# A change to a kernel

A Trainium2 kernel in raw Bass. Each change is traced through the code before it is run; then its result is given, and at the end why.

## The inputs

From the reference program:

~~~python
kernel_name = 'mk_flamingo_gated_d4_seqx_r4_4b5ea9'
~~~

The reference program's inputs, by name, type and shape:

~~~text
x: float32 [4, 512, 256]
ctx_1024: float32 [4, 64, 256]
mask_BxS_ff1: float32 [4, 512]
mask_BxS2_ik0: int32 [4, 64]
g_xattn: float32 [4]
g_ffn: float32 [4]
L0_xattn_Wf: float32 [256, 256]
L0_xattn_Wh: float32 [256, 256]
L0_xattn_b_att: float32 [256]
L0_xattn_v: float32 [256]
L0_xattn_W_ih0: float32 [1024, 512]
L0_xattn_W_hh0: float32 [1024, 256]
L0_xattn_b_ih0: float32 [1024]
L0_xattn_b_hh0: float32 [1024]
L0_xattn_W_ih1: float32 [1024, 256]
L0_xattn_W_hh1: float32 [1024, 256]
L0_xattn_b_ih1: float32 [1024]
L0_xattn_b_hh1: float32 [1024]
L0_ffn_w1: float32 [8, 256, 1024]
L0_ffn_b1: float32 [8, 1024]
L0_ffn_w2: float32 [8, 1024, 256]
L0_ffn_b2: float32 [8, 256]
L0_ffn_wr: float32 [256, 8]
L0_ffn_br: float32 [8]
L1_xattn_Wq_c: float32 [256, 256]
L1_xattn_bq_c: float32 [256]
L1_xattn_Wk_s: float32 [256, 256]
L1_xattn_bk_s: float32 [256]
L1_xattn_Wv_s: float32 [256, 256]
L1_xattn_bv_s: float32 [256]
L1_xattn_Wq_s: float32 [256, 256]
L1_xattn_bq_s: float32 [256]
L1_xattn_Wk_c: float32 [256, 256]
L1_xattn_bk_c: float32 [256]
L1_xattn_Wv_c: float32 [256, 256]
L1_xattn_bv_c: float32 [256]
L1_xattn_Wg: float32 [256, 512]
L1_xattn_bg: float32 [256]
L1_ffn_router_w: float32 [256, 8]
L1_ffn_w1: float32 [8, 256, 512]
L1_ffn_w3: float32 [8, 256, 512]
L1_ffn_w2: float32 [8, 512, 256]
L2_xattn_Ws: float32 [256, 256]
L2_xattn_W: float32 [256, 256]
L2_xattn_w: float32 [256, 1]
L2_xattn_b: float32 [1, 256]
L2_xattn_Wcw: float32 [1, 256]
L2_xattn_bcw: float32 [1]
L2_xattn_Wcb: float32 [1, 256]
L2_xattn_bcb: float32 [1]
L2_ffn_Wr: float32 [256, 8]
L2_ffn_br: float32 [8]
L2_ffn_W1: float32 [8, 256, 1024]
L2_ffn_b1: float32 [8, 1024]
L2_ffn_W2: float32 [8, 1024, 256]
L2_ffn_b2: float32 [8, 256]
L3_xattn_Wq: float32 [1024, 256]
L3_xattn_Wk: float32 [1024, 256]
L3_xattn_Wv: float32 [1024, 256]
L3_xattn_Wo: float32 [256, 1024]
L3_xattn_bo: float32 [256]
L3_ffn_rhs: float32 [256, 256]
~~~

## The kernel

This version passes the check below. Parts that the changes do not touch are left out, as marked.

~~~python
from contextlib import ExitStack
import concourse.bass as bass
from concourse import mybir
from concourse.alu_op_type import AluOpType as ALU
F32, BF16, F16, I32 = mybir.dt.float32, mybir.dt.bfloat16, mybir.dt.float16, mybir.dt.int32
ACT = mybir.ActivationFunctionType
AX = mybir.AxisListType
P = 128
B, S, C, D = 4, 512, 64, 256
N = B * S
K = D // P
E = 8
FW = 1024
# ... lines 14 to 16 left out
NG = 4 * D // P
QT = S // P
EPS = 1e-5
# ... lines 20 to 25 stand in the diff
WIDTH = dict(b_att=K, v=K, b_ih0=NG, b_hh0=NG, b_ih1=NG, b_hh1=NG, f0_b1=E * FW // P, f0_b2=E * K, f0_br=E,
             f2_b1=E * FW // P, f2_b2=E * K, f2_br=E, bq_c=K, bk_s=K, bv_s=K, bq_s=K, bk_c=K, bv_c=K, bg=K,
             ab=K, aw=K, wcw=K, wcb=K, bcw=1, bcb=1, bo=K, gx=4, gf=4)
VCOL, at = {}, 0
for name in VECS:
    VCOL[name] = at
    at += WIDTH[name]
NVEC = at
CONSTS = dict(ident=P, ones=P, mean=P, diag_b=B, before=E * E, upto=E * E, interp=S)
# ... lines 35 to 39 left out
class Line:
    def __init__(self, sem, steps):
        self.sem, self.n = sem, len(steps)
        self.pos = {s: i + 1 for i, s in enumerate(steps)}
        assert len(self.pos) == self.n
    def after(self, step, it=0):
        return self.sem, it * self.n + (self.pos[step] + 1)
    def before(self, it):
        return self.sem, it * self.n + 1
def build(nc, dram, out):
    ctx = ExitStack()
    with ctx:
        def sb(name, shape, dt=F32):
            return ctx.enter_context(nc.sbuf_tensor(name, shape, dt))
        def sem(name):
            return ctx.enter_context(nc.semaphore(name))
        def line(name, *steps):
            every_line[name.rsplit("_", 1)[1]].append(Line(sem(name), steps))
            return every_line[name.rsplit("_", 1)[1]][-1]
# ... lines 59 to 62 left out
        xT = sb("xT", [P, K, N])
        nT = sb("nT", [P, K, N])
        big = sb("big", [P, 2, 8192])
        wbuf = sb("wbuf", [P, 2, 4096])
        hist_h = sb("hist_h", [P, K, B, S + 1])
        hist_s = sb("hist_s", [P, K, B, S + 1])
        nb = sb("nb", [P, K, S])
        sq = sb("sq", [P, K, S])
        rstd = sb("rstd", [P, S])
        cst = sb("cst", [P, NCONST])
        vec = sb("vec", [P, NVEC])
# ... lines 74 to 79 stand in the diff
        def v_(name, i=0, n=1):
            return vec[:, VCOL[name] + i:VCOL[name] + i + n]
        ident, ones, mean_w = const("ident"), const("ones"), const("mean")
        def cols(t, off, shape, dt=F32):
            n = 1
            for s in shape:
                n *= s
            words = n * (2 if dt in (BF16, F16) else 4) // 4
            a = t[:, off:off + words]
            if dt != F32:
                a = a.bitcast(dt)
            if len(shape) == 2:
                a = a.rearrange("p (a b) -> p a b", a=shape[0])
            elif len(shape) == 3:
                a = a.rearrange("p (a b c) -> p a b c", a=shape[0], b=shape[1])
            return a
# ... lines 96 to 99 left out
        bigA, bigB, wflat = big[:, 0, :], big[:, 1, :], flat(wbuf)
        fh, fs, fn = flat(hist_h), flat(hist_s), flat(nT)
# ... lines 102 to 105 left out
        LN_PE, LN_ACT, LN_DVE = ("mean", "var"), ("squared", "std"), ("centered", "var_eps", "rstd", "normed")
        def ln_pe(pe, L, it, c):
# ... lines 108 to 110 left out
            pe.wait_ge(*L["act"].after("squared", it))
# ... lines 112 to 114 left out
        def ln_act(act, L, it):
            act.wait_ge(*L["dve"].after("centered", it))
            nc.scalar.activation(sq[:, :, :], nb[:, :, :], ACT.Square).then_inc(L["act"].sem, 1)
            act.wait_ge(*L["dve"].after("var_eps", it))
            nc.scalar.activation(rstd[:, :], rstd[:, :], ACT.Sqrt).then_inc(L["act"].sem, 1)
        def ln_dve(dve, L, it, c):
# ... lines 121 to 125 left out
            dve.wait_ge(*L["act"].after("std", it))
            nc.vector.reciprocal(rstd[:, :], rstd[:, :]).then_inc(L["dve"].sem, 1)
            dve.wait_ge(*L["dve"].after("rstd", it))
            nc.vector.tensor_tensor(nb[:, :, :], nb[:, :, :], over(rstd[:, :], K), ALU.mult).then_inc(L["dve"].sem, 1)
        def lines(name, **steps):
            return {e: line(f"{name}_{e}", *steps[e]) for e in steps}
        def finished(eng, L, iters=1):
            for e in L:
                eng.wait_ge(*L[e].before(iters))
# ... lines 135 to 142 left out
        whh = cols(wflat, 0, (2, K, 4 * D), F16)
        gat = cols(wflat, 2048, (2, 2, 4 * D), F16)
        wh = cols(wflat, 4096, (2, K, D), F16)
# ... lines 146 to 148 left out
        SLOT = {g: n for n, g in enumerate(sum(GROUPS.values(), ()))}
# ... lines 150 to 153 left out
        hp = sb("hp", [P, K, 2 * B], F16)
        def setup_sp(sp):
            sp.dma_start(vec[:, :], dram["vec"]).then_inc(in_small, 16)
# ... lines 157 to 159 left out
            sp.dma_start(xT[:, :, :], dram["xT"]).then_inc(in_x, 16)
            for dst, n in ((w_f, "w_f"), (w_at32, "w_at"), (w_x, "w_x"), (w_hh32, "w_hh"), (w_h32, "w_h")):
                sp.dma_start(dst, dram[n]).then_inc(in_rec, 16)
# ... lines 163 to 169 stand in the diff
            for a in range(K):
                for k in range(K):
                    i = nc.tensor.matmul(bank[a][:, 0:B * C], w_f[:, k, a * P:(a + 1) * P], ctxT[:, k, :],
# ... lines 173 to 180 left out
        def setup_act(act):
            act.wait_ge(in_small, 32)
            nc.scalar.activation(tgx[:, :], v_("gx", 0, 4), ACT.Tanh).then_inc(SU["act"].sem, 1)
            nc.scalar.activation(tgf[:, :], v_("gf", 0, 4), ACT.Tanh).then_inc(SU["act"].sem, 1)
            for a in range(K):
                act.wait_ge(*SU["pe"].after(f"fproj{a}"))
                nc.scalar.activation(fproj[:, a, :], bank[a][:, 0:B * C], ACT.Identity,
                                     bias=v_("b_att", a)).then_inc(SU["act"].sem, 1)
            for j in range(2):
                for u in range(2):
                    act.wait_ge(*SU["pe"].after(f"g{2 * j + u}"))
                    src, dst = bank[2 + 2 * j + u], g32[:, j, u * 512:(u + 1) * 512]
# ... lines 193 to 198 left out
        def setup_dve(dve):
            L = SU["dve"]
            dve.wait_ge(in_small, 32)
            nc.vector.tensor_tensor(b0[:, :], v_("b_ih0", 0, NG), v_("b_hh0", 0, NG), ALU.add).then_inc(L.sem, 1)
            nc.vector.tensor_tensor(b1[:, :], v_("b_ih1", 0, NG), v_("b_hh1", 0, NG), ALU.add).then_inc(L.sem, 1)
            nc.vector.tensor_copy(vrep[:, :, :], bcast(v_("v", 0, K), 32)).then_inc(L.sem, 1)
# ... lines 205 to 216 left out
            for n, src, dst in (("whh", w_hh32, whh), ("wh", w_h32, wh), ("gat", g32, gat)):
                if n == "gat":
                    dve.wait_ge(*SU["act"].after("g3"))
                else:
                    dve.wait_ge(*L.after("half_h"))
                nc.vector.tensor_copy(dst[:, 0], src).then_inc(L.sem, 1)
                dve.wait_ge(*L.after(f"{n}0"))
                nc.vector.tensor_tensor(src, src, dst[:, 0], ALU.subtract).then_inc(L.sem, 1)
# ... lines 225 to 230 stand in the diff
            pe.wait_ge(in_x, 16)
            pe.wait_ge(in_small, 32)
            finished(pe, {"act": SU["act"]})
            with pe.Fori(0, B) as c:
                pe.wait_ge(*XP["act"].before(c))
                pe.wait_ge(*XP["dve"].before(c))
# ... lines 237 to 245 left out
        def xproj_act(act):
            act.wait_ge(*SU["dve"].after("done"))
            with act.Fori(0, B) as c:
                ln_act(act, XP, c)
                for g in range(NG):
                    act.wait_ge(*XP["pe"].after(f"g{g}", c))
                    src, scale = bank[2 + g % 4][:, :], GS if g in (4, 5) else GS / 2
                    nc.scalar.activation(xp_hi[:, SLOT[g], bass.ds(c, 1), :].rearrange("p a s -> p (a s)"), src,
                                         ACT.Identity, bias=b0[:, g:g + 1], scale=scale).then_inc(XP["act"].sem, 1)
                    if g >= 2:
                        act.wait_ge(*XP["dve"].after(f"lo{g - 2}", c))
                    else:
                        act.wait_ge(*XP["pe"].after("var", c))
                    nc.scalar.activation(sq[:, g % 2, :], src, ACT.Identity, bias=b0[:, g:g + 1],
                                         scale=scale).then_inc(XP["act"].sem, 1)
        def xproj_dve(dve):
            dve.wait_ge(in_x, 16)
            with dve.Fori(0, B) as c:
                dve.wait_ge(*XP["pe"].before(c))
                ln_dve(dve, XP, c, c)
                for g in range(NG):
                    dve.wait_ge(*XP["act"].after(f"x{g}", c))
                    hi, lo = (t[:, SLOT[g], bass.ds(c, 1), :].rearrange("p a s -> p (a s)") for t in (xp_hi, xp_lo))
# ... lines 269 to 288 left out
        R = lines("rec", pool=("xp", "hist_h", "hist_s"), pe=("query0", "query1", "scores", "gates_f", "gates_ig", "gates_o"),
# ... lines 290 to 303 left out
        def rec_pe(pe):
# ... lines 305 to 307 left out
            with pe.Fori(0, S) as t:
                for lo in range(2):
                    pe.wait_ge(*R["dve"].after("h_lo" if lo else "h_hi", t))
                    for a in range(K):
                        pairs = [(k, part) for k in range(K) for part in range(2 - lo)]
# ... lines 313 to 367 left out
        def rec_act(act):
            nc.scalar.preload_act_table(ACT.Exp)
            with act.Fori(0, S) as t:
# ... lines 371 to 376 left out
                for u, (name, dst) in enumerate((("f", t_f), ("ig", t_ig), ("o", t_o))):
                    act.wait_ge(*R["pe"].after(f"gates_{name}", t))
                    n = len(GROUPS[name])
                    nc.scalar.activation(dst[:, :, :].rearrange("p g b -> p (g b)"), bank[3 + u][:, 0:n * B], ACT.Tanh,
                                         scale=1 / GS).then_inc(R["act"].sem, 1)
# ... lines 382 to 431 left out
        L2 = lines("lstm2", pe=tuple(f"g{g}" for g in range(NG)), act=(*(f"t{g}" for g in range(NG)), "tanh_c"),
# ... lines 433 to 453 left out
        def lstm2_act(act):
            rec_finished(act)
            with act.Fori(0, B) as c:
                act.wait_ge(*L2["dve"].before(c))
                for g in range(NG):
                    act.wait_ge(*L2["pe"].after(f"g{g}", c))
                    nc.scalar.activation(t2[:, g, :], bank[g % 4][:, :], ACT.Tanh, bias=b1[:, g:g + 1],
                                         scale=1.0 if g in (4, 5) else 0.5).then_inc(L2["act"].sem, 1)
                act.wait_ge(*L2["dve"].after("c", c))
                nc.scalar.activation(tc2, fc2, ACT.Tanh, scale=0.5).then_inc(L2["act"].sem, 1)
        def lstm2_dve(dve):
# ... lines 465 to 471 left out
            with dve.Fori(0, B) as c:
                s0 = hist_s[:, :, bass.ds(c, 1), 1:S + 1].rearrange("p k a s -> p k (a s)")
                dve.wait_ge(*L2["act"].after("t7", c))
                nc.vector.scalar_tensor_tensor(fc2, t2[:, 2:4, :], 1.0, s0, ALU.add, ALU.mult).then_inc(L2["dve"].sem, 1)
                nc.vector.scalar_tensor_tensor(ig2, t2[:, 0:2, :], 1.0, t2[:, 4:6, :], ALU.add,
                                               ALU.mult).then_inc(L2["dve"].sem, 1)
                dve.wait_ge(*L2["dve"].after("ig", c))
                nc.vector.scalar_tensor_tensor(fc2, fc2, 0.5, ig2, ALU.mult, ALU.add).then_inc(L2["dve"].sem, 1)
                dve.wait_ge(*L2["act"].after("tanh_c", c))
                nc.vector.scalar_tensor_tensor(ig2, t2[:, 6:8, :], 1.0, tc2, ALU.add, ALU.mult).then_inc(L2["dve"].sem, 1)
                dve.wait_ge(*L2["dve"].after("h", c))
                for k in range(K):
                    xs = xT[:, k, bass.ds(c * S, S)]
                    nc.vector.scalar_tensor_tensor(xs, ig2[:, k, :], tgh[:, 0:1], xs, ALU.mult,
                                                   ALU.add).then_inc(L2["dve"].sem, 1)
        wr = sb("wr", [P, K, E])
        T = N // P
# ... lines 489 to 491 left out
        m0, m1 = sb("m0", [P, T, E]), sb("m1", [P, T, E])
        r0, r1 = sb("r0", [P, T]), sb("r1", [P, T])
# ... lines 494 to 500 stand in the diff
        pair0, pair1 = cols(bigA, 2048, (T, E * E)), cols(bigA, 3072, (T, E * E))
        fo = sb("fo", [P, K, S])
        RANKED = ("gt", "equal", "tie", "pairs", "rank")
        SOFTMAX = ("max", "shift", "sum", "rsum", "probs")
        BEST2 = ("first", "second", "p1", "p2", "s1", "s2")
        ROUTE = [(*SOFTMAX, *RANKED, *BEST2, "s12", "rs12", "share", "gates"),
                 (*RANKED, *BEST2, "diff", "denom", "w1", "w2", "g1", "g2", "gates"),
                 (*SOFTMAX, *RANKED, "cum_in", "cum", "low", "first", "keep", "gates")]
# ... lines 509 to 531 stand in the diff
            def route_sp(sp):
                finished(sp, prev, prev_iters)
                sp.dma_start(wr[:, :, :], dram[f"f{n}_wr"]).then_inc(in_wr, 16)
                for half in range(2):
                    load_weights(sp, half, half)
                sp.wait_ge(*RT["act"].after("gT3"))
                sp.dma_start(gate_dram[n], gT).then_inc(out_gate, 16)
                sp.wait_ge(out_gate, 16 * (n + 1))
                for half in range(2):
                    load_gates(sp, half, half)
# ... lines 542 to 552 stand in the diff
                with pe.Fori(0, B) as c:
                    pe.wait_ge(*LR["dve"].before(c))
                    ln_pe(pe, LR, c, c)
                    pe.wait_ge(*LR["dve"].after("normed", c))
                    for q in range(QT):
                        for k in range(K):
                            i = nc.tensor.matmul(bank[2][:, q * E:(q + 1) * E], nb[:, k, q * P:(q + 1) * P], wr[:, k, :],
                                                 start=k == 0, stop=k == K - 1)
                    i.then_inc(LR["pe"].sem, 1)
# ... lines 562 to 566 left out
            def route_act(act):
# ... lines 568 to 579 left out
                    nc.scalar.activation(gT[:, b * S:(b + 1) * S], bank[3 + b][0:E, :], ACT.Copy).then_inc(RT["act"].sem, 1)
            def route_dve(dve):
                finished(dve, prev, prev_iters)
# ... lines 583 to 589 stand in the diff
                    if n == 1:
                        i = nc.vector.tensor_copy(dst, src)
                    else:
                        i = nc.vector.tensor_tensor(dst, src, over(v_(f"f{n}_br", 0, E), QT), ALU.add)
                    i.then_inc(LR["dve"].sem, 1)
                dve.wait_ge(*LR["dve"].before(B))
                L = RT["dve"]
                rank_by = lg
                if n != 1:
                    nc.vector.tensor_reduce(r0[:, :], lg[:, :, :], AX.X, ALU.max).then_inc(L.sem, 1)
                    dve.wait_ge(*L.after("max"))
                    nc.vector.tensor_tensor(lg[:, :, :], lg[:, :, :], bcast(r0[:, :], E), ALU.subtract).then_inc(L.sem, 1)
                    dve.wait_ge(*RT["act"].after("exp"))
                    nc.vector.tensor_reduce(r0[:, :], gates[:, :, :], AX.X, ALU.add).then_inc(L.sem, 1)
# ... lines 604 to 620 left out
                dve.wait_ge(*L.after("pairs"))
                nc.vector.tensor_reduce(rank[:, :, :], p0, AX.X, ALU.add).then_inc(L.sem, 1)
                dve.wait_ge(*L.after("rank"))
                if n == 2:
                    nc.vector.tensor_tensor(p0, p0, j_of, ALU.mult).then_inc(L.sem, 1)
                    dve.wait_ge(*L.after("cum_in"))
                    nc.vector.tensor_reduce(m0[:, :, :], p0, AX.X, ALU.add).then_inc(L.sem, 1)
# ... lines 628 to 641 left out
                nc.vector.tensor_reduce(r0[:, :], pair0[:, :, 0:E], AX.X, ALU.add).then_inc(L.sem, 1)
                nc.vector.tensor_reduce(r1[:, :], pair1[:, :, 0:E], AX.X, ALU.add).then_inc(L.sem, 1)
# ... lines 644 to 653 left out
                nc.vector.tensor_tensor(r1[:, :], r1[:, :], r0[:, :], ALU.subtract).then_inc(L.sem, 1)
# ... lines 655 to 659 left out
                nc.vector.tensor_tensor(r1[:, :], r1[:, :], r0[:, :], ALU.mult).then_inc(L.sem, 1)
                dve.wait_ge(*L.after("w2"))
                nc.vector.tensor_tensor(m0[:, :, :], m0[:, :, :], bcast(r0[:, :], E), ALU.mult).then_inc(L.sem, 1)
# ... lines 663 to 699 stand in the diff
                with act.Fori(0, E) as ex_:
# ... lines 701 to 747 stand in the diff
        w_g = cols(bigB, 3072, (2 * K, D))
        ctxb = sb("ctxb", [P, K, 2 * C])
        qcT, kcT = cols(bigA, 0, (K, S)), cols(bigA, 1024, (K, S))
        c2s, s2c = cols(bigA, 2048, (K, S)), cols(bigA, 3072, (K, S))
        vc = cols(bigA, 4096, (QT, D))
        gate1, mix = cols(bigA, 5120, (K, S)), cols(bigA, 6144, (K, S))
        ksT, qsT = cols(fh, 0, (K, C)), cols(fh, 128, (K, C))
        vs = fh[0:C, 256:512]
        s1 = cols(fh, 512, (QT, C))
        s2 = fh[0:C, 1024:1536]
        s1T = fh[0:C, 1536:2048]
# ... lines 759 to 886 left out
        def x1_dve(dve):
            L = X1["dve"]
            finished(dve, F0, E * B)
            nc.vector.tensor_scalar(bgh[:, :], v_("bg", 0, K), 0.5, None, ALU.mult).then_inc(X1C.sem, 1)
            nc.vector.tensor_scalar(tg1h[:, :], tgx[:, 1:2], 0.5, None, ALU.mult).then_inc(X1C.sem, 1)
            with dve.Fori(0, B) as c:
                dve.wait_ge(*X1["pe"].before(c))
                nc.vector.tensor_copy(ctxb[:, :, 0:C], ctxT[:, :, bass.ds(c * C, C)]).then_inc(L.sem, 1)
# ... lines 895 to 897 left out
                nc.vector.tensor_reduce(mx1[:, :], sc, AX.X, ALU.max).then_inc(L.sem, 1)
                dve.wait_ge(*X1["pe"].after("s2", c))
                nc.vector.tensor_reduce(mx2[0:C, :], bank[4][0:C, :], AX.X, ALU.max).then_inc(L.sem, 1)
                dve.wait_ge(*L.after("mx2", c))
                nc.vector.tensor_scalar(mx2[0:C, :], mx2[0:C, :], -SC1, None, ALU.mult).then_inc(L.sem, 1)
                nc.vector.tensor_tensor(s1, sc, bcast(mx1[:, :], C), ALU.subtract).then_inc(L.sem, 1)
                dve.wait_ge(*X1["act"].after("e1", c))
                nc.vector.tensor_reduce(sum1[:, :], s1, AX.X, ALU.add).then_inc(L.sem, 1)
# ... lines 906 to 920 left out
                nc.vector.tensor_tensor(mix, c2s, s2c, ALU.subtract).then_inc(L.sem, 1)
# ... lines 922 to 924 left out
                dve.wait_ge(*L.after("prod", c))
                nc.vector.scalar_tensor_tensor(mix, s2c, 2.0, mix, ALU.mult, ALU.add).then_inc(L.sem, 1)
                dve.wait_ge(*L.after("mix", c))
# ... lines 928 to 934 stand in the diff
        mask_i = cols(bigB, 1024, (1, B * C))[:, 0, :].bitcast(I32)
        mask = bigB[:, 1280:1536]
        wcr = cols(bigB, 1536, (2, K * P))
# ... lines 938 to 941 left out
        h2 = [cols(bigA, i * 1024, (K, S)) for i in range(NH2)]
        r2 = cols(bigA, 4096, (NR2, S))
        rhoT = bigA[0:C, 5632:6144]
        rho = cols(bigA, 6144, (QT, C))
# ... lines 946 to 949 left out
        ws = sb("ws", [P, 2, QT])
# ... lines 951 to 961 left out
        def x2_pe(pe):
            finished(pe, F1, E * B)
            pe.wait_ge(in_x2, 48)
            pe.wait_ge(*X2S["dve"].before(1))
# ... lines 966 to 1000 left out
        def x2_act(act):
# ... lines 1002 to 1011 left out
            with act.Fori(0, B) as c:
                ln_act(act, X2, c)
                act.wait_ge(*X2["pe"].after("feat1", c))
                for t in range(C):
                    if t >= NH2:
                        act.wait_ge(*X2["dve"].after(f"r{t - NH2}", c))
                    for a in range(K):
                        i = nc.scalar.activation(h2[t % NH2][:, a, :], bank[2 + a][:, :], ACT.Tanh,
                                                 bias=txtT[:, a, bass.ds(c * C + t, 1)])
# ... lines 1021 to 1028 left out
        def x2_dve(dve):
# ... lines 1030 to 1043 left out
            with dve.Fori(0, B) as c:
# ... lines 1045 to 1059 left out
                nc.vector.tensor_tensor(rho, bank[5][:, 0:QT * C].rearrange("p (q n) -> p q n", q=QT),
                                        over(mask[:, bass.ds(c * C, C)], QT), ALU.add).then_inc(L.sem, 1)
                dve.wait_ge(*L.after("masked", c))
                nc.vector.tensor_reduce(mx1[:, :], rho, AX.X, ALU.max).then_inc(L.sem, 1)
                dve.wait_ge(*L.after("mx", c))
                nc.vector.tensor_tensor(rho, rho, bcast(mx1[:, :], C), ALU.subtract).then_inc(L.sem, 1)
                dve.wait_ge(*X2["act"].after("exp", c))
                nc.vector.tensor_reduce(sum1[:, :], rho, AX.X, ALU.add).then_inc(L.sem, 1)
                dve.wait_ge(*L.after("sum", c))
                nc.vector.reciprocal(sum1[:, :], sum1[:, :]).then_inc(L.sem, 1)
                for m, (w, s_) in enumerate((("ew", "sw"), ("eb", "sb"))):
                    if m:
                        dve.wait_ge(*L.after("sw", c))
                    nc.vector.tensor_tensor(eu, rho, over(u2[:, m, bass.ds(c * C, C)], QT), ALU.mult).then_inc(L.sem, 1)
                    dve.wait_ge(*L.after(w, c))
                    nc.vector.tensor_reduce(ws[:, m, :], eu, AX.X, ALU.add).then_inc(L.sem, 1)
                dve.wait_ge(*L.after("sb", c))
                nc.vector.tensor_tensor(ws[:, 0, :], ws[:, 0, :], sum1[:, :], ALU.mult).then_inc(L.sem, 1)
                nc.vector.tensor_tensor(ws[:, 1, :], ws[:, 1, :], sum1[:, :], ALU.mult).then_inc(L.sem, 1)
                dve.wait_ge(*X2["act"].after("bs", c))
                for m in range(2):
                    for q in range(QT):
                        i = nc.vector.tensor_scalar(diag[:, m, q * P:(q + 1) * P], ident, ws[:, m, q:q + 1], None, ALU.mult)
                i.then_inc(L.sem, 1)
                dve.wait_ge(*X2["pe"].after("bc0", c))
                nc.vector.tensor_tensor(y2, nb[:, :, :], over(bank[6][:, :], K), ALU.mult).then_inc(L.sem, 1)
                dve.wait_ge(*X2["pe"].after("bc1", c))
                dve.wait_ge(*L.after("scaled", c))
                nc.vector.tensor_tensor(y2, y2, over(bank[7][:, :], K), ALU.add).then_inc(L.sem, 1)
                dve.wait_ge(*L.after("moved", c))
# ... lines 1090 to 1096 stand in the diff
        w_q3, w_k3, w_v3 = (cols(bigB, 2048 * i, (K, INNER)) for i in range(3))
        w_o3 = cols(bigB, 6144, (HP, D))
        q3, p3T = cols(bigA, 0, (HP, S)), cols(bigA, 4096, (HP, S))
        o3 = cols(fh, 0, (HP, S))
        kbd = cols(fs, 0, (HP, 2 * C))
        vbd = cols(fs, 1024, (HP, 2 * DH))
        p3 = cols(fs, 2048, (HEADS, C))
# ... lines 1104 to 1106 left out
        X3 = lines("x3", pe=(*LN_PE, "k", "v", *(f"q{i}" for i in range(HP)),
# ... lines 1108 to 1113 left out
        def x3_load(sp):
            finished(sp, X2, B)
            for dst, n in ((w_q3, "x3_wq"), (w_k3, "x3_wk"), (w_v3, "x3_wv"), (w_o3, "x3_wo")):
                sp.dma_start(dst, dram[n]).then_inc(in_x3, 16)
        def x3_pe(pe):
# ... lines 1119 to 1121 left out
            with pe.Fori(0, B) as c:
                pe.wait_ge(*X3["dve"].before(c))
# ... lines 1124 to 1206 left out
        def x3_dve(dve):
# ... lines 1208 to 1211 left out
            with dve.Fori(0, B) as c:
# ... lines 1213 to 1237 left out
                for k in range(K):
                    dve.wait_ge(*X3["act"].after(f"y{k}", c))
                    xs = xT[:, k, bass.ds(c * S, S)]
# ... lines 1241 to 1391 left out
        def _(pe):
# ... lines 1393 to 1397 left out
            f0_route_pe(pe)
            f0_pe(pe)
            x1_pe(pe)
            f1_route_pe(pe)
            f1_pe(pe)
            x2_pe(pe)
            f2_route_pe(pe)
            f2_pe(pe)
            x3_pe(pe)
            f3_pe(pe)
        @block.gpsimd
# ... lines 1409 to 1414 stand in the diff
            setup_act(act)
            xproj_act(act)
            rec_act(act)
            lstm2_act(act)
            f0_route_act(act)
            f0_act(act)
            x1_act(act)
            f1_route_act(act)
            f1_act(act)
# ... lines 1424 to 1453 left out
def pack(inp):
    import numpy as np
    arr = {k: np.asarray(v) for k, v in inp.items()}
    def col(a):
# ... lines 1458 to 1460 left out
    x0, x1, x2, x3 = (f"L{i}_xattn_" for i in range(4))
# ... lines 1462 to 1472 left out
    vec = np.ascontiguousarray(np.concatenate([vecs[n] for n in VECS], axis=1))
# ... lines 1474 to 1477 left out
    before, upto = ((j < i).astype(np.float32).reshape(1, -1), (j <= i).astype(np.float32).reshape(1, -1))
    pos = np.clip((np.arange(S) + 0.5) * (C / S) - 0.5, 0.0, C - 1)
    lo = np.floor(pos).astype(int)
    hi = np.minimum(lo + 1, C - 1)
# ... lines 1482 to 1493 left out
    return dict(
        vec=vec, cst=cst, ctxT=feature_major(ctx), ctxTq=feature_major(ctxq), xT=feature_major(arr["x"].reshape(N, D)),
# ... lines 1496 to 1520 left out
~~~

## The check

Each version is built for the chip and then run in the instruction-level simulator with its race detector on. The run must end, and the outputs must be finite and agree with the reference within bounds. A version can fail by a data race, a semaphore race, a deadlock, NaN or inf, wrong values, a read of memory that it has not written, or a refusal by the build. The simulator fills memory that was never written with NaN and refuses most reads of bytes that still belong to an earlier tile.

## Change 1, to the kernel above

~~~diff
--- before.py
+++ after.py
@@ -20,6 +20,7 @@
 ROUND = 1.5 * 2.0 ** 23
 NEG = 1e30
 HS = 16.0
+WS = 64.0
 GS = 256.0
 VECS = ["b_att", "v", "b_ih0", "b_hh0", "b_ih1", "b_hh1", "f0_b1", "f0_b2", "f0_br", "f2_b1", "f2_b2", "f2_br",
         "bq_c", "bk_s", "bv_s", "bq_s", "bk_c", "bv_c", "bg", "ab", "aw", "wcw", "wcb", "bcw", "bcb", "bo", "gx", "gf"]
@@ -74,6 +75,7 @@
         ctxT = sb("ctxT", [P, K, B * C])
         tgx = sb("tgx", [P, 4])
         tgf = sb("tgf", [P, 4])
+        tgf_w = sb("tgf_w", [P, 4])
         bank = [ctx.enter_context(nc.psum_tensor(f"bank{i}", [P, 512], F32)) for i in range(8)]
         def const(name):
             return cst[:, CCOL[name]:CCOL[name] + CONSTS[name]]
@@ -163,7 +165,7 @@
         SU = lines("setup", pe=("fproj0", "fproj1", "g0", "g1", "g2", "g3"),
                    act=("tgx", "tgf", "fproj0", "fproj1", "g0", "g1", "g2", "g3"),
                    dve=("b0", "b1", "vrep", "zero_h", "ident16", "b0_ifo", "b0_g", "b0_o", "b1_half", "b1_half2", "half_hh",
-                        "half_h", *(f"{w}{i}" for w in ("whh", "wh", "gat") for i in range(3)), "zero_h_t", "done"))
+                        "half_h", *(f"{w}{i}" for w in ("whh", "wh", "gat") for i in range(3)), "zero_h_t", "tgf_w", "b2_0", "b2_2", "done"))
         def setup_pe(pe):
             pe.wait_ge(in_ctx, 32)
             pe.wait_ge(in_rec, 80)
@@ -225,6 +227,10 @@
                 dve.wait_ge(*L.after(f"{n}1"))
                 nc.vector.tensor_copy(dst[:, 1], src).then_inc(L.sem, 1)
             nc.vector.memset(h_t[:, :, :], 0.0).then_inc(L.sem, 1)
+            nc.vector.tensor_scalar(tgf_w[:, :], tgf[:, :], 1 / WS, None, ALU.mult).then_inc(L.sem, 1)
+            for n in (0, 2):
+                nc.vector.tensor_scalar(v_(f"f{n}_b2", 0, E * K), v_(f"f{n}_b2", 0, E * K), WS, None,
+                                        ALU.mult).then_inc(L.sem, 1)
             nc.vector.memset(s_t[:, :, :], 0.0).then_inc(L.sem, 1)
         XP = lines("xproj", pe=(*LN_PE, *(f"g{g}" for g in range(NG))), act=(*LN_ACT, *(f"{u}{g}" for g in range(NG) for u in ("hi", "x"))), dve=(*LN_DVE, *(f"lo{g}" for g in range(NG))))
         def xproj_pe(pe):
@@ -494,7 +500,8 @@
         in_wr, in_w, in_gate, out_gate = sem("in_wr"), [sem("in_w0"), sem("in_w1")], [sem("in_gate0"), sem("in_gate1")], \
             sem("out_gate")
         gate_dram = [nc.dram_tensor(f"gates_of_layer{i}", (E, N), F32, kind="Internal").ap() for i in range(3)]
-        hid = cols(bigA, 0, (FW // P, S))
+        n16 = [cols(fn, u * N, (K, N), F16) for u in range(2)]
+        hid16 = cols(bigA, 0, (2, FW // P, S), F16)
         silu = cols(bigA, 2048, (FW1 // P, S))
         gate_bc = [bigA[:, 4096:6144], bigA[:, 6144:8192]]
         gT = bigA[0:E, 0:N]
@@ -509,23 +516,28 @@
         def expert_layer(n, prev, prev_iters):
             F = FW1 if n == 1 else FW
             FT = F // P
-            LR = lines(f"ln{n}", pe=(*LN_PE, "logits"), act=LN_ACT, dve=(*LN_DVE, "logits", "stored"))
+            LR = lines(f"ln{n}", pe=(*LN_PE, "logits"), act=LN_ACT, dve=(*LN_DVE, "n_hi", "n_lo", "logits"))
             RT = lines(f"route{n}", pe=("gT0", "gT1", "gT2", "gT3"), act=("exp", "gT0", "gT1", "gT2", "gT3"),
                        dve=ROUTE[n])
-            XL = lines(f"experts{n}",
-                       pe=(*(f"{u}{f}" for f in range(FT) for u in (("gate", "up") if n == 1 else ("up",))), "out0", "out1"),
-                       act=tuple(f"act{f}" for f in range(FT)),
-                       dve=(*((f"hid{f}" for f in range(FT)) if n == 1 else ()), "gated0", "gated1", "x0", "x1"))
+            X = f"experts{n}"
+            XL = dict(up=line(f"{X}_up_pe", *(f"{u}{f}" for f in range(FT) for u in (("gate", "up") if n == 1 else ("up",)))),
+                      out=line(f"{X}_out_pe", "out0", "out1"),
+                      act=line(f"{X}_act", *(f"{u}{f}" for f in range(FT) for u in (("silu",) if n == 1 else ("hi", "h")))),
+                      hid=line(f"{X}_hid_dve", *(f"{u}{f}" for f in range(FT)
+                                                 for u in (("h", "hi", "lo") if n == 1 else ("lo",)))),
+                      add=line(f"{X}_add_dve", "gated0", "gated1", "x0", "x1"))
+            SPLIT = line(f"{X}_split_pool", "hi", "lo")
             names = ("f1_w1", "f1_w3", "f1_w2") if n == 1 else (f"f{n}_w1", f"f{n}_w2")
             w_base = 16 * (E // 2) * sum(3 if i == 1 else 2 for i in range(n))
             g_base = 16 * (E // 2) * n
-            def weights(half):
-                o = wbuf[:, half, :]
-                if n == 1:
-                    return cols(o, 0, (K, F)), cols(o, K * F, (K, F)), cols(o, 2 * K * F, (FT, D))
-                return cols(o, 0, (K, F)), cols(o, K * F, (FT, D))
+            WN = (3 if n == 1 else 2) * K * F
+            w16 = [cols(t, 0, (2, WN), F16) for t in (fh, fs)]
+            def weights(o):
+                up = [o[:, m * K * F:(m + 1) * K * F].rearrange("p (k f) -> p k f", k=K) for m in range(WN // (K * F) - 1)]
+                d = o[:, WN - FT * D:WN].rearrange("p (f d) -> p f d", f=FT)
+                return [*up, d]
             def load_weights(sp, e, half):
-                for dst, nm in zip(weights(half), names):
+                for dst, nm in zip(weights(wbuf[:, half, :]), names):
                     sp.dma_start(dst, dram[nm][bass.ds(e, 1)].rearrange("a p k f -> p (a k) f")).then_inc(in_w[half], 16)
             def load_gates(sp, e, half):
                 sp.dma_start(gate_bc[half], gate_dram[n][bass.ds(e, 1), :].to_broadcast([P, N])).then_inc(in_gate[half], 16)
@@ -542,11 +554,25 @@
             def experts_sp(sp):
                 with sp.Fori(1, E // 2) as ep:
                     for half in range(2):
-                        done = (ep * 2 + half - 1) * B
-                        sp.wait_ge(*XL["pe"].before(done))
-                        load_weights(sp, ep * 2 + half, half)
-                        sp.wait_ge(*XL["dve"].before(done))
-                        load_gates(sp, ep * 2 + half, half)
+                        e = ep * 2 + half
+                        sp.wait_ge(*SPLIT.before(e - 1))
+                        load_weights(sp, e, half)
+                        sp.wait_ge(*XL["add"].before((e - 1) * B))
+                        load_gates(sp, e, half)
+            def experts_pool(pool):
+                finished(pool, prev, prev_iters)
+                def split(ep, half):
+                    pool.wait_ge(in_w[half], (ep + 1) * 16 * len(names) + w_base)
+                    w32, hi, lo = wbuf[:, half, 0:WN], w16[half][:, 0, :], w16[half][:, 1, :]
+                    nc.gpsimd.tensor_scalar(hi, w32, WS, None, ALU.mult).then_inc(SPLIT.sem, 1)
+                    pool.wait_ge(*SPLIT.after("hi", ep * 2 + half))
+                    nc.gpsimd.scalar_tensor_tensor(lo, w32, WS, hi, ALU.mult, ALU.subtract).then_inc(SPLIT.sem, 1)
+                for half in range(2):
+                    split(0, half)
+                with pool.Fori(1, E // 2) as ep:
+                    for half in range(2):
+                        pool.wait_ge(*XL["out"].before((ep * 2 + half - 1) * B))
+                        split(ep, half)
             def route_pe(pe):
                 finished(pe, prev, prev_iters)
                 pe.wait_ge(in_wr, 16 * (n + 1))
@@ -583,7 +609,10 @@
                 with dve.Fori(0, B) as c:
                     ln_dve(dve, LR, c, c)
                     dve.wait_ge(*LR["dve"].after("normed", c))
-                    nc.vector.tensor_copy(nT[:, :, bass.ds(c * S, S)], nb[:, :, :]).then_inc(LR["dve"].sem, 1)
+                    n_hi, n_lo = (t[:, :, bass.ds(c * S, S)] for t in n16)
+                    nc.vector.tensor_copy(n_hi, nb[:, :, :]).then_inc(LR["dve"].sem, 1)
+                    dve.wait_ge(*LR["dve"].after("n_hi", c))
+                    nc.vector.tensor_tensor(n_lo, nb[:, :, :], n_hi, ALU.subtract).then_inc(LR["dve"].sem, 1)
                     dve.wait_ge(*LR["pe"].after("logits", c))
                     dst = lg[:, bass.ds(c * QT, QT), :]
                     src = bank[2][:, 0:QT * E].rearrange("p (q e) -> p q e", e=E)
@@ -663,37 +692,54 @@
                 nc.vector.tensor_tensor(m1[:, :, :], m1[:, :, :], bcast(r1[:, :], E), ALU.mult).then_inc(L.sem, 1)
                 dve.wait_ge(*L.after("g2"))
                 nc.vector.tensor_tensor(gates[:, :, :], m0[:, :, :], m1[:, :, :], ALU.add).then_inc(L.sem, 1)
+            PARTS = ((0, 0), (1, 0), (0, 1))
+            UP_BANKS = 2 if n == 1 else 4
             def experts_pe(pe):
                 pe.wait_ge(*RT["act"].after("gT3"))
                 pe.wait_ge(*LR["dve"].before(B))
-                outs = [bank[6], bank[7]]
-                def up(f, half, c, it):
-                    r = [nT[:, k, bass.ds(c * S, S)] for k in range(K)]
-                    for m in range(2 if n == 1 else 1):
-                        ps = bank[2 * m + f % 2] if n == 1 else bank[f % 3]
-                        for k in range(K):
-                            i = nc.tensor.matmul(ps[:, :], weights(half)[m][:, k, f * P:(f + 1) * P], r[k],
-                                                 start=k == 0, stop=k == K - 1)
-                        i.then_inc(XL["pe"].sem, 1)
+                w = [[weights(w16[half][:, part, :]) for part in range(2)] for half in range(2)]
+                def up(f, half, c):
+                    for m in range(len(w[half][0]) - 1):
+                        pairs = [(k, *p) for k in range(K) for p in PARTS]
+                        for j, (k, wp, np_) in enumerate(pairs):
+                            i = nc.tensor.matmul(bank[m * UP_BANKS + f % UP_BANKS][:, :], w[half][wp][m][:, k, f * P:(f + 1) * P],
+                                                 n16[np_][:, k, bass.ds(c * S, S)], start=j == 0, stop=j == len(pairs) - 1)
+                        i.then_inc(XL["up"].sem, 1)
                 def down(f, half, it):
                     if f == 0:
-                        pe.wait_ge(*XL["dve"].before(it))
-                    pe.wait_ge(*(XL["dve"].after(f"hid{f}", it) if n == 1 else XL["act"].after(f"act{f}", it)))
+                        pe.wait_ge(*XL["add"].before(it))
+                    pe.wait_ge(*XL["hid"].after(f"lo{f}", it))
                     for h in range(K):
-                        i = nc.tensor.matmul(outs[h][:, :], weights(half)[-1][:, f, h * P:(h + 1) * P], hid[:, f, :],
-                                             start=f == 0, stop=f == FT - 1)
+                        for wp, hp_ in PARTS:
+                            i = nc.tensor.matmul(bank[6 + h][:, :], w[half][wp][-1][:, f, h * P:(h + 1) * P], hid16[:, hp_, f, :],
+                                                 start=f == 0 and wp + hp_ == 0, stop=f == FT - 1 and hp_ == 1)
                         if f == FT - 1:
-                            i.then_inc(XL["pe"].sem, 1)
-                with pe.Fori(0, E // 2) as ep:
+                            i.then_inc(XL["out"].sem, 1)
+                def chunk(it, half, c, next_half, next_c):
+                    for f in range(2, FT + 2):
+                        if n == 1:
+                            pe.wait_ge(*XL["hid"].after(f"hi{f - 2}", it))
+                        if f < FT:
+                            up(f, half, c)
+                        elif next_half is not None:
+                            up(f - FT, next_half, next_c)
+                        down(f - 2, half, it)
+                def pair(ep, last):
                     for half in range(2):
-                        with pe.Fori(0, B) as c:
-                            pe.wait_ge(in_w[half], (ep + 1) * 16 * len(names) + w_base)
-                            it = (ep * 2 + half) * B + c
-                            up(0, half, c, it)
-                            for f in range(1, FT):
-                                up(f, half, c, it)
-                                down(f - 1, half, it)
-                            down(FT - 1, half, it)
+                        e = ep * 2 + half
+                        with pe.Fori(0, B - 1) as c:
+                            chunk(e * B + c, half, c, half, c + 1)
+                        if last and half == 1:
+                            chunk(e * B + B - 1, half, B - 1, None, None)
+                        else:
+                            pe.wait_ge(*SPLIT.after("lo", e + 1))
+                            chunk(e * B + B - 1, half, B - 1, 1 - half, 0)
+                pe.wait_ge(*SPLIT.after("lo", 0))
+                for f in range(2):
+                    up(f, 0, 0)
+                with pe.Fori(0, E // 2 - 1) as ep:
+                    pair(ep, False)
+                pair(E // 2 - 1, True)
             def experts_act(act):
                 act.wait_ge(out_gate, 16 * (n + 1))
                 act.wait_ge(*RT["dve"].before(1))
@@ -701,47 +747,74 @@
                     with act.Fori(0, B) as c:
                         it = ex_ * B + c
                         for f in range(FT):
+                            ps = bank[f % UP_BANKS][:, :]
                             if n == 1:
-                                act.wait_ge(*XL["pe"].after(f"gate{f}", it))
-                                i = nc.scalar.activation(silu[:, f, :], bank[f % 2][:, :], ACT.Silu)
+                                act.wait_ge(*XL["up"].after(f"gate{f}", it))
+                                nc.scalar.activation(silu[:, f, :], ps, ACT.Silu, scale=1 / WS).then_inc(XL["act"].sem, 1)
+                                continue
+                            act.wait_ge(*XL["up"].after(f"up{f}", it))
+                            func, col = ACT.Gelu if n == 0 else ACT.Relu, VCOL[f"f{n}_b1"] + f
+                            b = vec[:, bass.ds(ex_ * FT + col, 1)]
+                            nc.scalar.activation(hid16[:, 0, f, :], ps, func, bias=b, scale=1 / WS).then_inc(XL["act"].sem, 1)
+                            if f >= 2:
+                                act.wait_ge(*XL["hid"].after(f"lo{f - 2}", it))
                             else:
-                                act.wait_ge(*XL["pe"].after(f"up{f}", it))
-                                col = VCOL[f"f{n}_b1"] + f
-                                i = nc.scalar.activation(hid[:, f, :], bank[f % 3][:, :], ACT.Gelu if n == 0 else ACT.Relu,
-                                                         bias=vec[:, bass.ds(ex_ * FT + col, 1)])
-                            i.then_inc(XL["act"].sem, 1)
+                                act.wait_ge(*XL["hid"].before(it))
+                            nc.scalar.activation(sq[:, f % 2, :], ps, func, bias=b, scale=1 / WS).then_inc(XL["act"].sem, 1)
             def experts_dve(dve):
                 dve.wait_ge(out_gate, 16 * (n + 1))
-                with dve.Fori(0, E // 2) as ep:
+                def low(f, it):
+                    hi, lo, h = hid16[:, 0, f, :], hid16[:, 1, f, :], sq[:, f % 2, :]
+                    if n == 1:
+                        dve.wait_ge(*XL["act"].after(f"silu{f}", it))
+                        dve.wait_ge(*XL["up"].after(f"up{f}", it))
+                        for dst in (h, hi):
+                            nc.vector.scalar_tensor_tensor(dst, bank[UP_BANKS + f % UP_BANKS][:, :], 1 / WS, silu[:, f, :],
+                                                           ALU.mult, ALU.mult).then_inc(XL["hid"].sem, 1)
+                        dve.wait_ge(*XL["hid"].after(f"hi{f}", it))
+                    else:
+                        dve.wait_ge(*XL["act"].after(f"h{f}", it))
+                    nc.vector.tensor_tensor(lo, h, hi, ALU.subtract).then_inc(XL["hid"].sem, 1)
+                def add(ep, half, c):
+                    dve.wait_ge(in_gate[half], (ep + 1) * 16 + g_base)
+                    ex_ = ep * 2 + half
+                    it = ex_ * B + c
+                    g = gate_bc[half][:, bass.ds(c * S, S)]
+                    for h in range(K):
+                        dve.wait_ge(*XL["out"].after(f"out{h}", it))
+                        if n == 1:
+                            i = nc.vector.tensor_tensor(fo[:, h, :], bank[6 + h][:, :], g, ALU.mult)
+                        else:
+                            col = VCOL[f"f{n}_b2"] + h
+                            i = nc.vector.scalar_tensor_tensor(fo[:, h, :], bank[6 + h][:, :],
+                                                               vec[:, bass.ds(ex_ * K + col, 1)], g, ALU.add, ALU.mult)
+                        i.then_inc(XL["add"].sem, 1)
+                    for h in range(K):
+                        dve.wait_ge(*XL["add"].after(f"gated{h}", it))
+                        xs = xT[:, h, bass.ds(c * S, S)]
+                        nc.vector.scalar_tensor_tensor(xs, fo[:, h, :], tgf_w[:, n:n + 1], xs, ALU.mult,
+                                                       ALU.add).then_inc(XL["add"].sem, 1)
+                def chunk(ep, half, c, last):
+                    it = (ep * 2 + half) * B + c
+                    for f in range(2, FT):
+                        low(f, it)
+                    if not last:
+                        for f in range(2):
+                            low(f, it + 1)
+                    add(ep, half, c)
+                for f in range(2):
+                    low(f, 0)
+                with dve.Fori(0, E // 2 - 1) as ep:
                     for half in range(2):
                         with dve.Fori(0, B) as c:
-                            dve.wait_ge(in_gate[half], (ep + 1) * 16 + g_base)
-                            ex_ = ep * 2 + half
-                            it = ex_ * B + c
-                            if n == 1:
-                                for f in range(FT):
-                                    dve.wait_ge(*XL["pe"].after(f"up{f}", it))
-                                    dve.wait_ge(*XL["act"].after(f"act{f}", it))
-                                    nc.vector.tensor_tensor(hid[:, f, :], silu[:, f, :], bank[2 + f % 2][:, :],
-                                                            ALU.mult).then_inc(XL["dve"].sem, 1)
-                            g = gate_bc[half][:, bass.ds(c * S, S)]
-                            for h in range(K):
-                                dve.wait_ge(*XL["pe"].after(f"out{h}", it))
-                                if n == 1:
-                                    i = nc.vector.tensor_tensor(fo[:, h, :], bank[6 + h][:, :], g, ALU.mult)
-                                else:
-                                    col = VCOL[f"f{n}_b2"] + h
-                                    i = nc.vector.scalar_tensor_tensor(fo[:, h, :], bank[6 + h][:, :],
-                                                                       vec[:, bass.ds(ex_ * K + col, 1)], g,
-                                                                       ALU.add, ALU.mult)
-                                i.then_inc(XL["dve"].sem, 1)
-                            for h in range(K):
-                                dve.wait_ge(*XL["dve"].after(f"gated{h}", it))
-                                xs = xT[:, h, bass.ds(c * S, S)]
-                                nc.vector.scalar_tensor_tensor(xs, fo[:, h, :], tgf[:, n:n + 1], xs, ALU.mult,
-                                                               ALU.add).then_inc(XL["dve"].sem, 1)
-            return XL, route_sp, experts_sp, route_pe, experts_pe, route_act, experts_act, route_dve, experts_dve
-        F0, f0_route_sp, f0_sp, f0_route_pe, f0_pe, f0_route_act, f0_act, f0_route_dve, f0_dve = expert_layer(0, L2, B)
+                            chunk(ep, half, c, False)
+                with dve.Fori(0, B) as c:
+                    chunk(E // 2 - 1, 0, c, False)
+                with dve.Fori(0, B - 1) as c:
+                    chunk(E // 2 - 1, 1, c, False)
+                chunk(E // 2 - 1, 1, B - 1, True)
+            return XL, route_sp, experts_sp, route_pe, experts_pe, route_act, experts_act, route_dve, experts_dve, experts_pool
+        F0, f0_route_sp, f0_sp, f0_route_pe, f0_pe, f0_route_act, f0_act, f0_route_dve, f0_dve, f0_pool = expert_layer(0, L2, B)
         in_x1 = sem("in_x1")
         w_x1 = cols(bigB, 0, (6, K, D))
         WQC, WKS, WVS, WQS, WKC, WVC = range(6)
@@ -928,7 +1001,7 @@
                 for k in range(K):
                     xs = xT[:, k, bass.ds(c * S, S)]
                     nc.vector.scalar_tensor_tensor(xs, mix[:, k, :], tg1h[:, 0:1], xs, ALU.mult, ALU.add).then_inc(L.sem, 1)
-        F1, f1_route_sp, f1_sp, f1_route_pe, f1_pe, f1_route_act, f1_act, f1_route_dve, f1_dve = \
+        F1, f1_route_sp, f1_sp, f1_route_pe, f1_pe, f1_route_act, f1_act, f1_route_dve, f1_dve, f1_pool = \
             expert_layer(1, X1, B)
         in_x2 = sem("in_x2")
         w_s, w_w = cols(bigB, 0, (K, D)), cols(bigB, 512, (K, D))
@@ -1090,7 +1163,7 @@
                 for k in range(K):
                     xs = xT[:, k, bass.ds(c * S, S)]
                     nc.vector.scalar_tensor_tensor(xs, y2[:, k, :], tgx[:, 2:3], xs, ALU.mult, ALU.add).then_inc(L.sem, 1)
-        F2, f2_route_sp, f2_sp, f2_route_pe, f2_pe, f2_route_act, f2_act, f2_route_dve, f2_dve = \
+        F2, f2_route_sp, f2_sp, f2_route_pe, f2_pe, f2_route_act, f2_act, f2_route_dve, f2_dve, f2_pool = \
             expert_layer(2, X2, B)
         in_x3 = sem("in_x3")
         HP = HEADS // 2
@@ -1409,6 +1482,9 @@
         def _(pool):
             opened(pool, "pool")
             rec_pool(pool)
+            f0_pool(pool)
+            f1_pool(pool)
+            f2_pool(pool)
         @block.scalar
         def _(act):
             opened(act, "act")
~~~

### Trace

1. Hunks in order.
   - `WS = 64`. New `tgf_w` [P,4].
   - Three more `setup_dve` steps, scaling `tgf` and both `b2` vectors.
   - `nT` becomes two fp16 halves, `n16`. `hid` becomes `hid16 = cols(bigA, 0, (2, FW // P, S), F16)`. `silu` keeps its address.
   - Lines `up`, `out`, `act`, `hid`, `add` and `SPLIT` replace three lines. `w16` goes into `fh` and `fs`.
   - `experts_sp` gets new waits, and `experts_pool` is new.
   - `route_dve` writes hi and lo parts.
   - PE is software-pipelined over chunks. ACT writes `hid16` and `sq`. DVE has `low`, `add` and `chunk`.
   - Return tuples grow, and three calls are added on the pool engine.

2. Setup counts. The names after `zero_h_t` are `tgf_w`, `b2_0`, `b2_2`, `done`. The instructions after the `h_t` memset are one scale, two scales in the loop, then the `s_t` memset: four and four. `tgf` comes from ACT before `g3`, and DVE has waited for `g3`. `vec` arrived with `in_small` 32. The names and order agree.

3. Are the new lines opened? The key is `name.rsplit("_", 1)[1]`, so `experts0_up_pe` gives `pe`, `..._hid_dve` gives `dve`, and `..._split_pool` gives `pool`, which already exists for `rec`. `before(0)` is 1 and `after` adds one, as in the unchanged `Line`. `finished` walks all five entries of XL.

4. Sizes. For n=0, WN = 2·2·1024 = 4096. Two fp16 copies take 4096 words, and `fh` holds 2·4·513 = 4104. `n16[u]` takes N = 2048 words, two of them 4096 = K·N. `hid16` takes 2·8·512 fp16 = 4096 words, bigA 0..4096, and `gate_bc` starts at 4096. All fit.

5. Weight buffers. For e=2, half 0:
   - SP waits `SPLIT.before(1)`, so both splits of expert 0 have read `wbuf` half 0.
   - Pool then waits for `in_w` and `out.before(B)`, so every matmul of expert 0 is complete.
   - PE waits `SPLIT.after("lo", 2)` before its first `up` of expert 2.
   - `lo` waits for `hi`. Both operands are in SBUF, which Pool can reach.
   - The first split waits for all of L2, so the recurrence's history is finished.

6. Layer 0 pipeline, FT=8, banks f%4. `up(4)` rewrites bank 0 after `down(1)` has waited for `lo1`, so ACT's two reads for f=0 are over. `up(0, next)` comes at loop f=8, after `down(5)`. ACT then writes hi0, whose reader `down(0)` is past; hi1 follows `up(1, next)`, after `down(6)`. `sq[f % 2]` waits for `lo{f-2}`, or for the whole previous iteration. lo0 of the next chunk is written after h0, also past `down(0)`. No overlap in this layer.

7. Could PE and DVE block each other? DVE runs low(2..7), low(0..1) of the next trip, then `add`. PE issues both next `up`s before `down(6)` and `down(7)`, and those downs need only lo6 and lo7. The next `down(0)` needs `add` of this trip, which needs only out1 from PE. The final trip omits the lookahead on both sides. It drains.

8. Layer 1 addresses. `hid16` is laid out for FW//P = 8 rows even when n=1. Part 0 row f is at words 256f. Part 1 row f is at words 2048 + 256f. `silu` is `cols(bigA, 2048, (FW1 // P, S))`, with row f at words 2048 + 512f. The line defining FW1 is left out; `silu` ending at `gate_bc` allows at most four rows, so take FT=4. Then:
   - silu0 is 2048..2560, the words of lo0 and lo1.
   - silu1 is 2560..3072, the words of lo2 and lo3.

   The old fp32 `hid` used only words 0..2048 in this layer.

9. Does the order of accesses save this sharing? Within a trip, DVE `low(0)` reads silu0 for h and hi, waits for hi0, then writes lo0. `low(2)` writes lo2 at 2560..2816 after `low(1)` has consumed silu1. Those are one engine's ordered uses and close.

10. Across trips, PE runs, for it=0:
    - f=2: `up(2)`, `down(0)`.
    - f=3: `up(3)`, `down(1)`.
    - f=4: wait hi2, `up(0, next)`, `down(2)`.
    - f=5: wait hi3, `up(1, next)`, `down(3)`.

    ACT's silu0 of trip 1 waits for `gate0` of trip 1. The Trainium skill's tensor-engine page states that matmuls start and complete in program order, so `down(0)` and `down(1)` are complete and lo0 and lo1 are dead. That half closes.

11. silu1 of trip 1 is written after `act.wait_ge(*XL["up"].after(f"gate{f}", it))` and nothing else, because the n=1 branch ends in `continue`. `gate1` of trip 1 is incremented inside `up(1, next)`, before `down(3)` of trip 0 is issued. `down(3)` reads lo3 at words 2816..3072, inside silu1. DVE's write of lo3 waits only for hi3, and PE's `up(1, next)` also waits only for hi3. So no wait orders ACT's silu1 write with DVE's lo3 write, nor with PE's read of lo3.

12. Does another wait give that order by a longer path? ACT before silu1 has passed silu0 of trip 1, which rests on gate0. Gate0 precedes `down(2)` and knows nothing of lo3. PE's wait for `lo3` is inside `down(3)`, after the gate1 increment. No path exists. With FT=3, lo2 falls in silu1 in the same manner; with FT=2, lo0 falls in silu0 ahead of `down(0)`.

13. Other new accesses in layer 1. Gate and up banks f%2 and 2+f%2 are reused after hi{f-2}, which implies both reads. DVE's `sq` is private to DVE there. `out_gate` is waited by ACT and DVE before bigA's `gT` is overwritten. These hold.

14. Weighing. Build rules, spaces and progress show no fault, and layer 0 traces clean. The riskiest place is the `silu`/`hid16` overlap, reached on every trip but the last of layer 1, with conflicting ACT write, DVE write and PE read unordered on every schedule. The race detector should name it before values are compared; wrong values would be the secondary effect.

Verdict before the run: it fails with a data race (chance of passing: 4 in 100).

### Result

The version was refused by the build.

~~~text
ValueError: I-5318: Engine Pool is invalid for TensorScalarPtr instruction. Must be DVE. A scalar_tensor_tensor runs only on the Vector engine (DVE), and the compiler refuses the program. Use nc.vector.scalar_tensor_tensor
  line 1481, in build: @block.gpsimd
  line 1485, in _: f0_pool(pool)
  line 571, in experts_pool: split(0, half)
  line 569, in split: nc.gpsimd.scalar_tensor_tensor(lo, w32, WS, hi, ALU.mult, ALU.subtract).then_inc(SPLIT.sem, 1)
~~~

## Trying a fix

The message's last line, 569, is the second instruction of `split`: `nc.gpsimd.scalar_tensor_tensor(lo, w32, WS, hi, ...)`. Lines 571, 1485 and 1481 are its callers. That instruction is DVE-only; step 5 checked its waits and memory, not its engine. The `tensor_scalar` before it was accepted. The repair must form `w32 * WS - hi` with Pool instructions: after `hi`, scale `w32` in place, then subtract. `SPLIT` gains one step, so its waits recount themselves, and SP still reloads only after `lo`. Splitting on Pool stays as intended. Two further places are mended: the `silu`/`hid16` overlap of steps 8 to 11, by giving `hid16` FT rows, and layer 1's `sq[f % 2]`, where `h{f}` is written with no wait for `lo{f-2}`, its reader.

~~~diff
--- before.py
+++ after.py
@@ -502,5 +502,4 @@
         gate_dram = [nc.dram_tensor(f"gates_of_layer{i}", (E, N), F32, kind="Internal").ap() for i in range(3)]
         n16 = [cols(fn, u * N, (K, N), F16) for u in range(2)]
-        hid16 = cols(bigA, 0, (2, FW // P, S), F16)
         silu = cols(bigA, 2048, (FW1 // P, S))
         gate_bc = [bigA[:, 4096:6144], bigA[:, 6144:8192]]
@@ -517,4 +516,5 @@
             F = FW1 if n == 1 else FW
             FT = F // P
+            hid16 = cols(bigA, 0, (2, FT, S), F16)
             LR = lines(f"ln{n}", pe=(*LN_PE, "logits"), act=LN_ACT, dve=(*LN_DVE, "n_hi", "n_lo", "logits"))
             RT = lines(f"route{n}", pe=("gT0", "gT1", "gT2", "gT3"), act=("exp", "gT0", "gT1", "gT2", "gT3"),
@@ -527,5 +527,5 @@
                                                  for u in (("h", "hi", "lo") if n == 1 else ("lo",)))),
                       add=line(f"{X}_add_dve", "gated0", "gated1", "x0", "x1"))
-            SPLIT = line(f"{X}_split_pool", "hi", "lo")
+            SPLIT = line(f"{X}_split_pool", "hi", "scaled", "lo")
             names = ("f1_w1", "f1_w3", "f1_w2") if n == 1 else (f"f{n}_w1", f"f{n}_w2")
             w_base = 16 * (E // 2) * sum(3 if i == 1 else 2 for i in range(n))
@@ -567,5 +567,7 @@
                     nc.gpsimd.tensor_scalar(hi, w32, WS, None, ALU.mult).then_inc(SPLIT.sem, 1)
                     pool.wait_ge(*SPLIT.after("hi", ep * 2 + half))
-                    nc.gpsimd.scalar_tensor_tensor(lo, w32, WS, hi, ALU.mult, ALU.subtract).then_inc(SPLIT.sem, 1)
+                    nc.gpsimd.tensor_scalar(w32, w32, WS, None, ALU.mult).then_inc(SPLIT.sem, 1)
+                    pool.wait_ge(*SPLIT.after("scaled", ep * 2 + half))
+                    nc.gpsimd.tensor_tensor(lo, w32, hi, ALU.subtract).then_inc(SPLIT.sem, 1)
                 for half in range(2):
                     split(0, half)
@@ -769,4 +771,5 @@
                         dve.wait_ge(*XL["act"].after(f"silu{f}", it))
                         dve.wait_ge(*XL["up"].after(f"up{f}", it))
+                        dve.wait_ge(*(XL["hid"].after(f"lo{f - 2}", it) if f >= 2 else XL["hid"].before(it)))
                         for dst in (h, hi):
                             nc.vector.scalar_tensor_tensor(dst, bank[UP_BANKS + f % UP_BANKS][:, :], 1 / WS, silu[:, f, :],
~~~

No `scalar_tensor_tensor` remains on Pool, and scaling by 64 in place is exact barring overflow. With the likely FT of 4, layer 1's `hid16` ends at word 2048, where `silu` begins. The added DVE wait names only counts that DVE has already issued, so it cannot block. Risks are Pool's mixed fp32 and fp16 subtraction, a fault in left-out lines that the refusal hid, and the numerical bounds. These leave passing more likely than not. Chance of passing: 77 in 100.

The patched version passed the check.

The run confirms that Pool's in-place `tensor_scalar` and mixed `tensor_tensor` build, and that the outputs agree within bounds; the patched version was not run on a chip. The patch cures the fault and keeps the split on Pool, giving up the fused instruction for two and one more wait. The `hid16` move was argued from a guess at FW1. No run tested it or the `sq` wait alone. The try was wrong to say that `h{f}` is written with no wait for `lo{f-2}`: before `lo{f-1}`, DVE already waits for `hi{f-1}`, and that count includes the increment of `lo{f-2}`. The same holds across trips, so step 13 was right that `sq` is safe, and the added wait mends nothing.

## Why change 1 failed

The rule that decides the case is the one in the message: an instruction kind must be one that its engine may issue, whatever its operands, addresses or waits. The kernel kept to it before the change, because its printed calls of this kind are all under `nc.vector`. Scaling by 64, a power of two, is exact for ordinary fp32 values, so a separate scale and subtraction leave `lo` with the meaning of the fused form.

On a chip. The build refuses this version, so no program exists and nothing reaches a chip.

The trace in hindsight. Step 5 went wrong. It said "Both operands are in SBUF, which Pool can reach." That tests the memory and not whether the engine may issue the instruction. Step 14 repeated it as "Build rules, spaces and progress show no fault". Step 7 also has an order wrong: "PE issues both next `up`s before `down(6)` and `down(7)`". The loop in `chunk` issues `up(0, next)`, `down(6)`, `up(1, next)`, `down(7)`. The conclusion that nothing blocks stands, because `down(6)` needs only `lo6`, which DVE issues before its `low` calls for the next trip.

The race of steps 8 to 12 follows from the code under the step's reading of FT. It was never run, because the build stopped first. The patched version does not have it: `hid16 = cols(bigA, 0, (2, FT, S), F16)` takes 512·FT words, at most 2048 for the four rows that `silu` can hold, so in layer 1 it ends no later than where `silu` starts.

To carry over. When a change gives an instruction to an engine, check that the engine may issue that kind as well as checking its operands and waits: `scalar_tensor_tensor` is refused on Pool, and a refusal by the build precedes any race.
